# A change to a kernel

A Trainium2 kernel in raw Bass. Each change is traced through the code before it is run; then its result is given, and at the end why.

## The inputs

From the reference program:

~~~python
kernel_name = 'mk_flamingo_gated_d1_seqx_r2_70ffd4'
~~~

The reference program's inputs, by name, type and shape:

~~~text
x: float32 [2, 2048, 512]
ctx_1024: float32 [2, 128, 512]
g_xattn: float32 [1]
g_ffn: float32 [1]
L0_xattn_Wq: float32 [512, 512]
L0_xattn_Wk: float32 [512, 512]
L0_xattn_Wv: float32 [512, 512]
L0_xattn_Wo: float32 [512, 512]
L0_xattn_bq: float32 [512]
L0_xattn_bk: float32 [512]
L0_xattn_bv: float32 [512]
L0_xattn_bo: float32 [512]
L0_ffn_k0: bool [1024, 2048]
L0_ffn_k1: bool [2048, 2048]
L0_ffn_k2: bool [2048, 512]
L0_ffn_s0: float32 []
L0_ffn_s1: float32 []
L0_ffn_s2: float32 []
~~~

## The kernel

This version passes the check below. Parts that the changes do not touch are left out, as marked.

~~~python
from contextlib import ExitStack
import concourse.bass as bass
from concourse import mybir
P = 128
def gated_block_kernel(nc: bass.Bass, x, ctx, g_xattn, g_ffn, Wq, Wk, Wv, Wo, bq, bk, bv, bo,
                       k0, k1, k2, s0, s1, s2, out):
    f32, f16, f8 = mybir.dt.float32, mybir.dt.float16, mybir.dt.float8e5
    u8, u32 = mybir.dt.uint8, mybir.dt.uint32
    ALU = mybir.AluOpType
    ACT = mybir.ActivationFunctionType
    AX = mybir.AxisListType
    TOKENS, D = x.shape
    KEYS_ALL = ctx.shape[0]
    BATCHES = KEYS_ALL // P
    F = k1.shape[0]
    HEAD = 32
    HEADS = D // HEAD
    KT = D // P
    FT = F // P
    G = HEADS // 4
    CHUNK = 256
    TT = CHUNK // P
    CHUNKS = TOKENS // CHUNK
    PER_BATCH = CHUNKS // BATCHES
    U = G * TT
    VW = 2 * HEAD + 2
    EPS = 1e-5
    XS = 64.0
    HS = 32.0
    W0S = 2.0
    WS = 256.0
    VS = 16.0
    PS = 1024.0
    W1S = 2.0 ** -11
    OUTS = 4.0 / (HS / 2 * W1S)
    SCALE = HEAD ** -0.5
    PAIRS = FT // 2
    GROUPS = PAIRS // 2
    HALF = CHUNK // 2
    QW = 2 * P
    A_L11, A_L12, A_S4, A_L22, A_S1, A_S2, A_S3 = range(7)
    B_R11, B_R22, B_R21, B_T1, B_T3, B_T2, B_T4 = range(7)
    A, B, C = range(3)
    STEPS = [(A_L11, B_R11, A, True), (A_L12, B_R21, B, True), (A_S2, B_T2, A, False),
             (A_S1, B_T1, C, True), (A_S3, B_T3, A, False), (A_L22, B_T4, A, False),
             (A_S4, B_R22, C, False)]
    P1, P2, P6, P5, P7, P4, P3 = range(7)
    PLAIN = [(0, (0, 1)), (0, (2, 3)), (0, (4, 5)), (0, (6, 7)), (1, (0, 1, 2)), (1, (3, 4, 5)), (1, (6, 7))]
    PLAIN_ENDS = (3, 6)
    SLOTS = [("L0", i, 0) for i in range(PAIRS)] + [("L2P", GROUPS - 1, h) for h in range(2)]
    for q in range(GROUPS):
        SLOTS += [("L1", q, s) for s in (P1, P2, P6, P5, P7)]
        SLOTS += [("L2", q - 1, h) for h in range(2)] if q else []
        SLOTS += [("L1", q, s) for s in (P4, P3)]
    WEAVE = {}
    def weave(slot, kind, n, ahead=1):
        WEAVE.setdefault(slot, []).append((ahead, (kind, n)))
    for g, slot in enumerate((1, 3, 5, 7)):
        weave(slot, "Q", g)
        weave(slot, "QS", g)
    for g, slot in enumerate((3, 5, 13, 17)):
        weave(slot, "QL", g)
    for u in range(U):
        weave(10 + 2 * u, "S", u)
        weave(11 + 2 * u, "PS", u)
        weave(15 + 2 * u, "PV", u)
    for t in range(TT):
        weave(28 + 2 * t, "CT", t)
        weave(31 + 2 * t, "WO", t)
        weave(32 + 2 * t, "N2", t)
        weave(33 + 2 * t, "T2", t)
    weave(31, "LOAD", 0)
    for t in range(TT):
        weave(36 + t, "LN", t, 2)
        weave(38 + t, "N1", t, 2)
        weave(39 + t, "T1", t, 2)
    LOOP_ITEMS = [item for slot in sorted(WEAVE) for _, item in WEAVE[slot]]
    def woven(s, last=False):
        return [(ahead, item) for ahead, item in WEAVE.get(s, ()) if not (last and (ahead == 2 or item[0] == "LOAD"))]
    FIRST = [(0, (kind, n)) for kind, n in (
        ("CX", 0), ("CX", 1), ("LN", 0), ("LN", 1), ("N1", 0), ("N1", 1), ("K", 0), ("T1", 0), ("T1", 1), ("K", 1),
        ("K", 2), ("K", 3), ("KM", 0), ("CUT_Q", 0), ("CUT_Q", 1), ("CUT_Q", 2), ("CUT_Q", 3), ("SCALARS", 0),
        ("KM", 1), ("Q", 0), ("KM", 2), ("V", 0), ("S", 0), ("Q", 1), ("KM", 3))]
    BETWEEN = {1: [("XB", 0), ("XB", 1)], 2: [("Q", 2)], 4: [("K", 4), ("Q", 3)], 5: [("K", 5), ("CUT_O", 0)],
               6: [("K", 6), ("CUT_O", 1), ("W0", 0)], 7: [("K", 7), ("CUT_O", 2), ("W0", 1)],
               8: [("CUT_O", 3), ("W0", 2)], 9: [("W0", 3)]}
    for k in range(U + 2):
        FIRST += [(0, (kind, k + ahead)) for kind, ahead in (("S", 1), ("EX", 0), ("PV", -2)) if 0 <= k + ahead < U]
        FIRST += [(0, item) for item in BETWEEN.get(k, ())]
        FIRST += [(0, ("PT", k - 1))] if 0 <= k - 1 < U else []
    FIRST += [(0, ("CT", 0)), (0, ("CT", 1))]
    FIRST += [(1, (kind, t)) for kind in ("LN", "N1", "T1") for t in range(TT)]
    FIRST += [(0, item) for item in (("WO", 0), ("WO", 1), ("N2", 0), ("N2", 1))]
    LAST_V = [(0, ("V", 1))]
    FIRST_PE = FIRST + LAST_V + [(0, ("T2", 0)), (0, ("T2", 1))]
    FIRST += [(0, ("T2", 0)), (0, ("T2", 1))] + LAST_V
    FIRST_ITEMS = [item for a, item in FIRST if a == 0]
    LATE_WEIGHTS = ({0: (0, 0), 2: (0, 1), 4: (1, 0), 6: (0, 2), 8: (0, 3), 10: (2, 0), 11: (1, 1), 13: (1, 2),
                     15: (1, 3), 17: (0, 4), 18: (3, 0), 19: (2, 1), 21: (2, 2), 23: (2, 3), 27: (1, 4),
                     29: (3, 1), 31: (3, 2), 33: (3, 3), 36: (2, 4)}, {9: (3, 4)})
    ON_PE = ("Q", "S", "PV", "WO")
    LOOP_BANK = {item: 5 + n % 3 for n, item in enumerate(i for i in LOOP_ITEMS if i[0] in ON_PE)}
    KIND_BANKS = {"CX": (6, 7), "K": (6, 7), "Q": (6, 7), "V": (4, 4), "S": (0, 1), "PT": (2, 3), "PV": (4, 5),
                  "T1": (2, 3), "CT": (2, 3), "WO": (0, 1), "T2": (6, 7)}
    FIRST_BANK = {item: KIND_BANKS[item[0]][item[1] % 2] for item in FIRST_ITEMS if item[0] in KIND_BANKS}
    def user_before(items, bank, item):
        before = [i for i in items[:items.index(item)] if bank.get(i) == bank[item]]
        return before[-1] if before else None
    es = ExitStack()
    with es:
        def sb(name, shape, dt):
            return es.enter_context(nc.sbuf_tensor(name, shape, dt))
        def sem(name):
            return es.enter_context(nc.semaphore(name))
        def pair_of(name):
            return [sem(name + "0"), sem(name + "1")]
        W0 = sb("W0", [P, KT, F], f8)
        W1 = sb("W1", [P, GROUPS, 7, PAIRS, QW], f8)
        W2 = sb("W2", [P, FT, D], f8)
# ... lines 120 to 122 left out
        V = sb("V", [P, BATCHES, HEADS, VW], f16)
# ... lines 124 to 128 left out
        Y = sb("Y", [P, TT, D], f32)
        X = sb("X", [P, TT, D], f32)
        R = sb("R", [P, TT, D], f32)
# ... lines 132 to 140 left out
        PT = sb("PT", [P, 2, 8, P], f16)
# ... lines 142 to 169 left out
        KHL = F_flat[:, 0:KT * BATCHES * P].bitcast(f16).rearrange("p (a k n) -> p a k n", a=2, k=KT)
# ... lines 171 to 173 left out
        banks = [es.enter_context(nc.psum_tensor(f"bank{n}", [P, 512], f32)) for n in range(8)]
        q_dram = nc.dram_tensor("q_bounce", (G, 2, HEAD, 4, CHUNK), f16, kind="Internal").ap()
        k_dram = nc.dram_tensor("k_bounce", (2, HEAD, KT, 4, BATCHES * P), f16, kind="Internal").ap()
# ... lines 177 to 210 left out
        NU, NT, NG, NX = U, TT, G, 3 * TT
        NP, NL1, NC, NH, NL2 = PAIRS, 7 * GROUPS, 3 * GROUPS, 4 * GROUPS, 2 * GROUPS
        CUT = {"T1": 0, "CT": TT, "T2": 2 * TT}
        def nth(chunk, per_chunk, n):
            return chunk * per_chunk + (n + 1)
        def nth_sent(chunk, per_chunk, n, each=16):
            return ((chunk - 1) * (per_chunk // 2) + (n // 2 + 1)) * each
        tanh_x, tanh_f, _, fin_part, sgn0, _, h_scale, _, _, fin, wo_scale, abs0, abs1 = (
            c[:, n:n + 1] for n in range(13))
        def wait_apart(engine, semaphore, value):
            engine.wait_ge(semaphore, value)
            engine.nop(nofuse=True)
# ... lines 223 to 226 left out
        def by_rows(w):
            return w.rearrange("(k p) n -> p k n", p=P)
        def to_all(v, n):
            return v.rearrange("(a n) -> a n", a=1).to_broadcast([P, n])
        k1_rows = k1.rearrange("(k p) (a q n) -> q a p k n", p=P, a=2, q=GROUPS)
        def load_k1(engine, q):
            for a in range(2):
                engine.dma_start(
                    W1[:, q, 2 * a:2 * a + 2].rearrange("p b i n -> p (b i) n").bitcast(u32),
                    k1_rows[q, a]).then_inc(k1_in[q], 16)
        @block.sync
        def _(sp):
            def load(to, source, semaphore):
                sp.dma_start(to, source).then_inc(semaphore, 16)
# ... lines 241 to 266 left out
            def attend(item, a):
                kind, n = item
                if kind in CUT:
                    k = CUT[kind] + n
                    wait_apart(sp, xs_lo, nth(a - 1, NX, k))
                    if kind == "T1":
                        wait_apart(sp, wo_done, nth(a - 1, NT, NT - 1))
                    if kind == "CT":
                        wait_apart(sp, q_done, nth(a, NG, NG - 1))
                    if kind == "T2":
                        wait_apart(sp, l0_done, nth(a - 1, NP, NP - 1))
                    dst = hT if kind == "T2" else xT
                    sp.dma_start_transpose(dst[:, :, n * P:(n + 1) * P],
                                           xs[:, k % 2].rearrange("p h d -> p (h d)"))\
                      .then_inc(crossed[k % 2], 16)
                if kind == "QS":
                    sp.wait_ge(q_lo, nth(a, NG, n))
                    if a >= 2:
                        sp.wait_ge(q_stacked[n % 2], nth_sent(a - 1, NG, n, 32))
                    for hl in range(2):
                        sp.dma_start(q_dram[n, hl].rearrange("d j q -> j d q"), Qhl[:, n % 2, hl, :])\
                          .then_inc(q_kept[n % 2], 16)
                if kind == "QL":
                    sp.wait_ge(q_kept[n % 2], nth_sent(a, NG, n, 32))
                    if n >= 2:
                        sp.wait_ge(s_done, nth(a, NU, TT * (n - 2) + TT - 1))
                    else:
                        sp.wait_ge(s_done, nth(a - 1, NU, TT * (n + 2) + TT - 1))
                    for r in range(2):
                        sp.dma_start(Qst[64 * r:64 * r + 64, n % 2, :, :].rearrange("p j q -> p (j q)"),
                                     q_dram[n].rearrange("h d j q -> (h d) (j q)"))\
                          .then_inc(q_stacked[n % 2], 16)
                if kind == "PS":
                    wait_apart(sp, p_lo, nth(a, NU, n))
                    wait_apart(sp, pv_done, nth(a, NU, n - 2))
                    sp.dma_start_transpose(PT[:, n % 2], Phl[:, n % 2].rearrange("p h k -> p (h k)"))\
                      .then_inc(p_crossed[n % 2], 16)
                if kind == "LOAD":
                    sp.wait_ge(xb_ready, nth(a, NT, NT - 1))
                    sp.dma_start(Y_flat, x_v[a + 1]).then_inc(x_loaded, 16)
            def keep_x1(a):
                sp.wait_ge(x1_ready, nth(a, NT, NT - 1))
                sp.dma_start(R_flat, X_flat).then_inc(r_copied, 16)
            def store(f):
                sp.wait_ge(out_ready, nth(f, NT, NT - 1))
                sp.dma_start(out_v[f], R_flat).then_inc(out_stored, 16)
            for a, item in FIRST:
                if a == 1:
                    attend(item, 1)
            keep_x1(0)
            for f in range(CHUNKS - 1):
                for s, slot in enumerate(SLOTS):
                    for ahead, item in woven(s, f == CHUNKS - 2):
                        attend(item, f + ahead)
                    if f and slot == ("L2P", GROUPS - 1, 1):
                        store(f - 1)
                    if f and slot == ("L1", 0, P6):
                        sp.wait_ge(out_stored, nth(f - 1, 16, 15))
                        keep_x1(f)
            store(CHUNKS - 2)
            sp.wait_ge(out_stored, nth(CHUNKS - 2, 16, 15))
            keep_x1(CHUNKS - 1)
            for t in range(TT):
                sp.wait_ge(out_ready, nth(CHUNKS - 1, NT, t))
                sp.dma_start(out.rearrange("(c p t) d -> c p t d", p=P, t=TT)[CHUNKS - 1, :, t],
                             R[:, t, :]).then_inc(out_stored, 16)
            sp.wait_ge(out_stored, (CHUNKS - 1 + TT) * 16)
        @block.gpsimd
        def _(pool):
            pool.memset(ident[:, :], 0.0).then_inc(ident_zero, 1)
            pool.wait_ge(ident_zero, 1)
            pool.affine_select(out=ident[:, :], in_=ident[:, :], compare_op=ALU.not_equal, fill=1.0,
                               base=0, pattern=[[-1, P]], channel_multiplier=1).then_inc(ident_made, 1)
            pool.memset(halves[:, 0, :], -0.5).then_inc(half_made, 1)
            pool.memset(halves[:, 1, :], EPS).then_inc(half_made, 1)
            pool.memset(ones_mask[:, :], 0xbcbcbcbc).then_inc(masks_made, 1)
            pool.memset(eleventh_mask[:, :], 0x90909090).then_inc(masks_made, 1)
            pool.memset(V[:, :, :, :], 1.0).then_inc(v_ones, 1)
            def prepare(item):
                kind, n = item
# ... lines 347 to 351 left out
                if kind == "KM":
                    pool.wait_ge(head_made, 4)
                    for hl in range(2):
                        if hl == 0:
                            pool.wait_ge(k_hi, n + 1)
                        else:
                            pool.wait_ge(k_lo, n + 1)
                        pool.tensor_tensor(
# ... lines 360 to 363 left out
            def add_bias(a, t):
                pool.tensor_tensor(X[:, t, :], Y[:, t, :], bo_b[:, :], ALU.add).then_inc(xb_ready, 1)
            def attend(item, a):
                kind, n = item
                if item == ("LN", TT - 1):
                    pool.wait_ge(ln_mv, a + 1)
                    pool.tensor_tensor(var_eps[:, :], mv[:, :, 1], halves[:, 1, :], ALU.add).then_inc(ln_var, 1)
                    pool.wait_ge(ln_var, a + 1)
                    pool.tensor_tensor(rstd[:, :], var_eps[:, :], halves[:, 0, :], ALU.pow).then_inc(ln_rstd, 1)
                if kind == "WO":
                    w = slice(n, n + 1)
                    pool.wait_ge(wo_mv, nth(a, NT, n))
                    pool.tensor_tensor(var_eps[:, w], mv[:, w, 1], halves[:, 1, w], ALU.add).then_inc(wo_var, 1)
                    pool.wait_ge(wo_var, nth(a, NT, n))
                    pool.tensor_tensor(rstd[:, w], var_eps[:, w], halves[:, 0, w], ALU.pow).then_inc(wo_rstd, 1)
                if kind == "XB":
                    if n == 0:
                        pool.wait_ge(const_step, 5)
                        pool.wait_ge(x_loaded, 16)
                    add_bias(0, n)
                if kind == "CT" and a:
                    if n == 0:
                        pool.wait_ge(r_copied, nth(a - 1, 16, 15))
                        pool.wait_ge(n2_ready, nth(a - 1, NT, NT - 1))
                        pool.wait_ge(x_loaded, nth(a, 16, 15))
                    add_bias(a, n)
                if kind == "PV" and a:
                    g, t = divmod(n, TT)
                    pool.wait_ge(pv_scaled, nth(a, NU, n))
                    heads = attn[:, t, g * P:(g + 1) * P].rearrange("p (j d) -> p j d", j=4)
                    pool.tensor_tensor(heads, pvs[:, n % 2, :, 0:HEAD], pvs[:, n % 2, :, HEAD:2 * HEAD],
                                       ALU.add).then_inc(attn_ready, 1)
            pool.wait_ge(half_made, 2)
            for a, item in FIRST:
                prepare(item)
                attend(item, a)
            for f in range(CHUNKS - 1):
                for s in range(len(SLOTS)):
                    for ahead, item in woven(s, f == CHUNKS - 2):
                        attend(item, f + ahead)
        @block.scalar
        def _(act):
            def load(to, source, semaphore):
                act.dma_start(to, source).then_inc(semaphore, 16)
            with nc.allow_non_contiguous_dma(reason="two biases of 2 KiB, one feature per row"):
                load(bk_c[:, :], bk.rearrange("(k p) -> p k", p=P), bk_in)
                load(bq_c[:, :], bq.rearrange("(k p) -> p k", p=P), bq_in)
            for n, s in enumerate((g_xattn, g_ffn, s0, s1, s2)):
                load(scal[:, n:n + 1], to_all(s, 1), scalars_in)
            load(bo_b[:, :], to_all(bo, D), bo_in)
            load(bv_b, to_all(bv, D), bv_in)
            def prepare(item):
                kind, n = item
                if kind == "K":
                    b, m = divmod(n, KT)
                    act.wait_ge(k_float, n + 1)
                    nc.scalar.activation(KHL[:, 0, m, b * P:(b + 1) * P], Kf[n], ACT.Copy).then_inc(k_hi, 1)
                if kind == "V":
                    act.wait_ge(v_float, n + 1)
                    act.wait_ge(v_ones, 1)
                    nc.scalar.activation(V[:, n, :, 0:HEAD], Vf.rearrange("p (h d) -> p h d", h=HEADS),
                                         ACT.Copy, scale=VS).then_inc(v_hi, 1)
                if kind == "CUT_Q":
                    act.wait_ge(wq_in, 16)
                    nc.scalar.activation(Wq_hi[:, n, :], Wq_f[:, n, :], ACT.Copy, scale=WS).then_inc(wq_hi, 1)
                if kind == "CUT_O":
# ... lines 430 to 434 left out
            def exponents(n, a, bank):
                act.wait_ge(s_max, nth(a, NU, n))
                if a or n >= 2:
                    act.wait_ge(p_lo, nth(a, NU, n - 2))
                for j in range(4):
                    last = nc.scalar.activation(
                        Pf[:, n % 2, j * P:(j + 1) * P], bank[:, j * P:(j + 1) * P], ACT.Exp,
                        bias=nmax[:, n % 2, j:j + 1], scale=1.0)
                last.then_inc(p_ready, 1)
            def query_parts(n, a, bank):
# ... lines 445 to 455 left out
                nc.scalar.activation(Qhl[:, n % 2, 0, :], bank[:, 0:CHUNK], ACT.Identity,
                                     bias=bq_c[:, n:n + 1], scale=1 / (XS * WS))
                if a or n:
                    act.wait_ge(q_lo, nth(a, NG, n - 1))
                nc.scalar.activation(Qf[:, :], bank[:, 0:CHUNK], ACT.Identity, bias=bq_c[:, n:n + 1],
                                     scale=1 / (XS * WS)).then_inc(q_split, 1)
            def attend_first(item):
                kind, n = item
                bank = banks[FIRST_BANK[item]] if item in FIRST_BANK else None
                if kind in CUT:
                    act.wait_ge(first_turned, CUT[kind] + n + 1)
                    if kind == "CT":
                        act.wait_ge(q_done, NG)
                    if kind == "T2":
                        act.wait_ge(const_step, 3)
                    to, scale = (hT, h_scale) if kind == "T2" else (xT, XS if kind == "T1" else 1.0)
                    nc.scalar.activation(to[:, 0:KT, n * P:(n + 1) * P], bank.rearrange("p (k n) -> p k n", k=KT),
                                         ACT.Copy, scale=scale).then_inc(first_hi, 1)
# ... lines 474 to 483 left out
            def attend(item, a):
                kind, n = item
                bank = banks[LOOP_BANK[item]] if kind in ON_PE else None
                if kind in CUT:
                    k = CUT[kind] + n
                    if kind == "CT":
                        act.wait_ge(attn_ready, nth(a, NU, (G - 1) * TT + n))
                        source, scale = attn[:, n, :], 1.0
                    elif kind == "T1":
                        act.wait_ge(n1_ready, nth(a, NT, n))
                        source, scale = xn[:, n % 2, :], XS
                    else:
                        act.wait_ge(n2_ready, nth(a, NT, n))
                        source, scale = xn[:, n % 2, :], h_scale
                    if k >= 2:
                        act.wait_ge(crossed[k % 2], nth_sent(a, NX, k - 2))
                    elif a >= 2:
                        act.wait_ge(crossed[k % 2], nth_sent(a - 1, NX, k + NX - 2))
                    nc.scalar.activation(xs[:, k % 2, 0, :], source, ACT.Copy, scale=scale).then_inc(xs_hi, 1)
                if kind == "Q":
                    query_parts(n, a, bank)
                if kind == "S":
                    exponents(n, a, bank)
                if kind == "PS":
                    act.wait_ge(p_ready, nth(a, NU, n))
                    if a == 1 and n < 2:
                        act.wait_ge(v_lo, BATCHES)
                    if n >= 2:
                        act.wait_ge(p_crossed[n % 2], nth_sent(a, NU, n - 2))
                    elif a >= 2:
                        act.wait_ge(p_crossed[n % 2], nth_sent(a - 1, NU, n + NU - 2))
                    nc.scalar.activation(Phl[:, n % 2, 0, :], Pf[:, n % 2, :], ACT.Copy, scale=PS)\
                        .then_inc(p_hi, 1)
            def pair_hi(i, f):
                if f == 0:
                    act.wait_ge(l0_relu, nth(0, NP, i))
                    nc.scalar.activation(H0[:, 0, i, 0:4, :], Fp[:, i % 3, 0:4, :], ACT.Copy).then_inc(l0_hi, 1)
                    return
                act.wait_ge(l0_t, nth(f - 1, NP, i))
                if i == 0:
                    act.wait_ge(l1_done, nth(f - 1, NL1, NL1 - 1))
                nc.scalar.activation(H0[:, 0, i], Fp[:, i % 3, 1:8, :], ACT.Copy).then_inc(l0_hi, 1)
            def take(q, s, f, to, bank):
                act.wait_ge(l1_done, nth(f, NL1, 7 * q + s))
                nc.scalar.activation(to[:, :, :], banks[bank][:, 0:CHUNK].rearrange("p (j n) -> p j n", j=2),
                                     ACT.Copy).then_inc(l1_copy, 1)
            def h1_part(q, half, late, hl):
                return h1[:, q % 2, hl, 2 * half:2 * half + 2, late * HALF:(late + 1) * HALF]
            def plain_half(q, half):
                act.wait_ge(l1_done, nth(0, NL1, 7 * q + PLAIN_ENDS[half]))
                if q >= 2 and half == 0:
                    act.wait_ge(l2_done, 2 * (q - 2) + 2)
                nc.scalar.activation(h1[:, q % 2, 0, 2 * half:2 * half + 2, :],
                                     banks[half][:, :].rearrange("p (j n) -> p j n", j=2), ACT.Relu)\
                    .then_inc(h1_hi, 2)
            def feed(slot, f):
                kind, n, s = slot
                if kind == "L0":
                    if f == 0 and n == 0:
                        act.wait_ge(k_kept, 32)
                    act.wait_ge(l0_done, nth(f, NP, n))
                    if n >= 3:
                        act.wait_ge(l0_lo, nth(f, NP, n - 3))
                    elif f:
                        act.wait_ge(l0_lo, nth(f - 1, NP, n - 3 + (NP + 2 - n) // 3 * 3))
                    nc.scalar.activation(Fp[:, n % 3, 0:4, :],
                                         banks[n % 3][:, :].rearrange("p (b n) -> p b n", b=4), ACT.Relu)\
                        .then_inc(l0_relu, 1)
                    if n >= 1:
                        pair_hi(n - 1, f)
                if slot == ("L2P", GROUPS - 1, 0):
                    pair_hi(PAIRS - 1, f)
                if kind == "L1" and f == 0:
                    if s in PLAIN_ENDS:
                        plain_half(n, PLAIN_ENDS.index(s))
                    return
                if kind == "L1":
                    if s == P1:
                        take(n, s, f, C11, A)
                    if s == P2:
                        if n >= 2:
                            act.wait_ge(l2_done, nth(f, NL2, 2 * (n - 2) + 1))
                        else:
                            act.wait_ge(l2_done, nth(f - 1, NL2, 2 * (n + 2) + 1))
                        act.wait_ge(l1_sum, nth(f - 1, NC, 3 * n))
                        nc.scalar.activation(h1_part(n, 0, 1, 0), C11[:, :, :], ACT.Relu).then_inc(h1_hi, 1)
                    if s == P6:
                        if n > 0:
                            act.wait_ge(h1_lo, nth(f, NH, 4 * (n - 1) + 3))
                        elif f >= 2:
                            act.wait_ge(h1_lo, nth(f - 1, NH, 4 * GROUPS - 1))
                        take(n, s, f, C12, A)
                    if s == P7:
                        take(n, s, f, C22, A)
                        act.wait_ge(l1_sum, nth(f - 1, NC, 3 * n + 1))
                        nc.scalar.activation(h1_part(n, 1, 0, 0), C22[:, :, :], ACT.Relu).then_inc(h1_hi, 1)
                    if s == P4:
                        act.wait_ge(l1_done, nth(f, NL1, 7 * n + s))
                        nc.scalar.activation(h1_part(n, 1, 1, 0),
                                             banks[A][:, 0:CHUNK].rearrange("p (j n) -> p j n", j=2), ACT.Relu)\
                            .then_inc(h1_hi, 1)
                    if s == P3:
                        act.wait_ge(l1_sum, nth(f - 1, NC, 3 * n + 2))
                        nc.scalar.activation(h1_part(n, 0, 0, 0), C12[:, :, :], ACT.Relu).then_inc(h1_hi, 1)
            for a, item in FIRST:
                prepare(item)
                if a == 0:
                    attend_first(item)
                else:
                    attend(item, a)
            for f in range(CHUNKS):
                for s, slot in enumerate(SLOTS):
                    feed(slot, f)
                    if f < CHUNKS - 1:
                        for ahead, item in woven(s, f == CHUNKS - 2):
                            attend(item, f + ahead)
        @block.vector
        def _(dve):
            V_ = nc.vector
            def follow_scalars():
                dve.wait_ge(scalars_in, 5 * 16)
                V_.tensor_scalar(c[:, 2:4], scal[:, 2:4], 0.0, None, ALU.is_ge).then_inc(const_step, 1)
                dve.wait_ge(const_step, 1)
                V_.tensor_scalar(c[:, 4:6], c[:, 2:4], 2.0, -1.0, ALU.mult, ALU.add).then_inc(const_step, 1)
                dve.wait_ge(const_step, 2)
                dve.wait_ge(const_tanh, 1)
                V_.tensor_scalar(h_scale, sgn0, HS / W0S, None, ALU.mult)
                V_.tensor_scalar(wo_scale, tanh_x, 1 / (VS * WS), None, ALU.mult)
                V_.tensor_scalar(fin_part, tanh_f, scal[:, 4:5], OUTS, ALU.mult, ALU.mult)
                V_.tensor_tensor(c[:, 11:13], scal[:, 2:4], c[:, 4:6], ALU.mult).then_inc(const_step, 1)
                dve.wait_ge(const_step, 3)
                V_.tensor_scalar(fin, fin_part, abs0, abs1, ALU.mult, ALU.mult)\
                    .then_inc(const_step, 1)
                dve.wait_ge(bo_in, 16)
                V_.tensor_scalar(bo_b[:, :], bo_b[:, :], tanh_x, None, ALU.mult).then_inc(const_step, 1)
            def words(w):
                return w.bitcast(u32)
            def follow_sign():
                sign_bits = w1_mask[:, :]
                V_.tensor_scalar(sign_bits, scal[:, 3:4].bitcast(u32), 31, 7, ALU.logical_shift_right,
                                 ALU.logical_shift_left).then_inc(const_step, 1)
                for n, shift in enumerate((8, 16)):
# ... lines 626 to 634 left out
            def attend_first(item):
                kind, n = item
                bank = banks[FIRST_BANK[item]] if item in FIRST_BANK else None
                if kind in CUT:
                    dve.wait_ge(first_hi, CUT[kind] + n + 1)
                    to, scale = (hT, h_scale) if kind == "T2" else (xT, XS if kind == "T1" else 1.0)
                    V_.scalar_tensor_tensor(
                        out=to[:, KT:2 * KT, n * P:(n + 1) * P], in0=bank.rearrange("p (k n) -> p k n", k=KT),
# ... lines 643 to 649 left out
                if kind == "PV":
# ... lines 651 to 661 left out
                    V_.tensor_tensor(heads, pvs[:, n % 2, :, 0:HEAD], pvs[:, n % 2, :, HEAD:2 * HEAD], ALU.add)\
                        .then_inc(attn_ready, 1)
            def attend(item, a, first=False):
                kind, n = item
                of = FIRST_BANK if first else LOOP_BANK
                bank = banks[of[item]] if kind in ON_PE else None
                if kind == "LN":
                    if n == 0:
                        dve.wait_ge(x_loaded, nth(a, 16, 15))
                    V_.bn_stats(stats[:, n, :], Y[:, n, :]).then_inc(ln_step, 1)
                    if n == TT - 1:
# ... lines 673 to 675 left out
                        last.then_inc(ln_mv, 1)
                if kind == "N1":
                    if n == 0:
                        dve.wait_ge(ln_rstd, a + 1)
                    V_.tensor_scalar(xn[:, n, :], Y[:, n, :], mv[:, n, 0:1], rstd[:, n:n + 1],
                                     ALU.subtract, ALU.mult).then_inc(n1_ready, 1)
                if kind in CUT and not first:
                    k = CUT[kind] + n
                    dve.wait_ge(xs_hi, nth(a - 1, NX, k))
                    if kind == "CT":
                        V_.tensor_tensor(xs[:, k % 2, 1, :], attn[:, n, :], xs[:, k % 2, 0, :], ALU.subtract)\
                            .then_inc(xs_lo, 1)
                    else:
                        V_.scalar_tensor_tensor(
                            out=xs[:, k % 2, 1, :], in0=xn[:, n % 2, :], scalar=XS if kind == "T1" else h_scale,
                            in1=xs[:, k % 2, 0, :], op0=ALU.mult, op1=ALU.subtract).then_inc(xs_lo, 1)
                if kind == "Q":
# ... lines 693 to 699 left out
                if kind == "PS":
                    dve.wait_ge(p_hi, nth(a, NU, n))
                    V_.scalar_tensor_tensor(out=Phl[:, n % 2, 1, :], in0=Pf[:, n % 2, :], scalar=PS,
                                            in1=Phl[:, n % 2, 0, :], op0=ALU.mult, op1=ALU.subtract)\
                        .then_inc(p_lo, 1)
                if kind == "PV" and not first:
                    v = bank[:, :].rearrange("p (j n) -> p j n", j=4)
                    dve.wait_ge(pv_done, nth(a, NU, n))
# ... lines 708 to 728 left out
            def pair_lo(i, f):
                dve.wait_ge(l0_hi, nth(f, NP, i))
                rows, of = (slice(0, 4), slice(0, 4)) if f == 0 else (slice(0, 7), slice(1, 8))
                V_.tensor_tensor(H0[:, 1, i, rows, :], Fp[:, i % 3, of, :], H0[:, 0, i, rows, :], ALU.subtract)\
                    .then_inc(l0_lo, 1)
            def add(q, s, f, to, bank):
                dve.wait_ge(l1_done, nth(f, NL1, 7 * q + s))
                V_.tensor_tensor(to[:, :, :], banks[bank][:, 0:CHUNK].rearrange("p (j n) -> p j n", j=2),
                                 to[:, :, :], ALU.add).then_inc(l1_sum, 1)
            def h1_part(q, half, late, hl):
                return h1[:, q % 2, hl, 2 * half:2 * half + 2, late * HALF:(late + 1) * HALF]
            def h1_rest(q, n, f, half, late, source):
                dve.wait_ge(h1_hi, nth(f, NH, 4 * q + n))
                V_.scalar_tensor_tensor(out=h1_part(q, half, late, 1), in0=source, scalar=0.0,
                                        in1=h1_part(q, half, late, 0), op0=ALU.max, op1=ALU.subtract)\
                    .then_inc(h1_lo, 1)
            def plain_rest(q, half):
                dve.wait_ge(h1_hi, 4 * q + 2 * half + 2)
                V_.scalar_tensor_tensor(out=h1[:, q % 2, 1, 2 * half:2 * half + 2, :],
                                        in0=banks[half][:, :].rearrange("p (j n) -> p j n", j=2), scalar=0.0,
                                        in1=h1[:, q % 2, 0, 2 * half:2 * half + 2, :], op0=ALU.max,
                                        op1=ALU.subtract).then_inc(h1_lo, 2)
            def feed(slot, f):
                kind, n, s = slot
                if kind == "L0":
                    if f:
                        Fi = Fp[:, n % 3]
                        dve.wait_ge(l0_relu, nth(f, NP, n))
                        V_.tensor_tensor(Fi[:, 4:6, :], Fi[:, 1:3, :], Fi[:, 0:1, :].to_broadcast([P, 2, HALF]),
                                         ALU.subtract).then_inc(l0_step, 1)
                        dve.wait_ge(l0_step, nth(f - 1, 2 * NP, 2 * n))
                        V_.tensor_tensor(Fi[:, 6, :], Fi[:, 5, :], Fi[:, 1, :], ALU.add).then_inc(l0_step, 1)
                        dve.wait_ge(l0_step, nth(f - 1, 2 * NP, 2 * n + 1))
                        V_.tensor_tensor(Fi[:, 7, :], Fi[:, 3, :], Fi[:, 6, :], ALU.subtract).then_inc(l0_t, 1)
                    if n >= 1:
                        pair_lo(n - 1, f)
                if slot == ("L2P", GROUPS - 1, 0):
                    pair_lo(PAIRS - 1, f)
                if kind == "L1" and f == 0:
                    if s == PLAIN_ENDS[0] + 1:
                        plain_rest(n, 0)
                    if s == PLAIN_ENDS[1]:
                        plain_rest(n, 1)
                    return
                if kind == "L1":
                    if s == P2:
                        dve.wait_ge(l1_copy, nth(f - 1, NC, 3 * n))
                        add(n, s, f, C11, B)
                    if s == P6:
                        h1_rest(n, 0, f, 0, 1, C11[:, :, :])
                    if s == P7:
                        dve.wait_ge(l1_copy, nth(f - 1, NC, 3 * n + 2))
                        add(n, s, f, C22, C)
                        h1_rest(n, 1, f, 1, 0, C22[:, :, :])
                    if s == P4:
                        h1_rest(n, 2, f, 1, 1, banks[A][:, 0:CHUNK].rearrange("p (j n) -> p j n", j=2))
                    if s == P3:
                        dve.wait_ge(l1_copy, nth(f - 1, NC, 3 * n + 1))
                        add(n, s, f, C12, C)
                        h1_rest(n, 3, f, 0, 0, C12[:, :, :])
            def finish(f):
                dve.wait_ge(r_copied, nth(f, 16, 15))
                for t in range(TT):
                    dve.wait_ge(l2_last, nth(f, NT, t))
                    V_.scalar_tensor_tensor(out=R[:, t, :], in0=banks[3 + t][:, :], scalar=fin,
                                            in1=R[:, t, :], op0=ALU.mult, op1=ALU.add)\
                        .then_inc(out_ready, 1)
# ... lines 796 to 842 left out
            def weight_step(q, step):
# ... lines 844 to 850 left out
                if step == 1:
                    dve.wait_ge(w1_signs, q + 1)
                    V_.tensor_tensor(Wg[:, A_S3], L11, L21, ALU.subtract, saturate=False).then_inc(made, 1)
                if step == 2:
                    V_.scalar_tensor_tensor(out=Wg[:, A_S1], in0=L21, scalar=-1.0, in1=L22, op0=ALU.mult,
                                            op1=ALU.subtract, saturate=False).then_inc(made, 1)
                if step == 3:
                    dve.wait_ge(made, 1)
                    V_.tensor_tensor(Wg[:, A_S2], L22, Wg[:, A_S3], ALU.subtract, saturate=False).then_inc(made, 1)
                if step == 4:
                    dve.wait_ge(made, 3)
                    dve.wait_ge(l1_done, nth(0, NL1, 7 * q + 6))
                    V_.tensor_tensor(Wg[:, A_S4], L12, Wg[:, A_S2], ALU.subtract, saturate=False).then_inc(made, 1)
            def last_weights():
                dve.wait_ge(k2_in, 16)
                dve.wait_ge(masks_made, 2)
                w2 = words(W2[:, :, :].rearrange("p k n -> p (k n)"))
                V_.tensor_scalar(w2, w2, 7, ones_mask[:, :], ALU.logical_shift_left, ALU.bitwise_xor)\
                    .then_inc(w2_made, 1)
            V_.memset(own_head[:, :], 0.0).then_inc(head_zero, 1)
            dve.wait_ge(head_zero, 1)
            for j in range(4):
                V_.memset(own_head[j * HEAD:(j + 1) * HEAD, j:j + 1], 1.0).then_inc(head_made, 1)
            for a, item in FIRST:
                prepare(item)
                if a == 0:
                    attend_first(item)
                attend(item, a, a == 0)
            for f in range(CHUNKS):
                for s, slot in enumerate(SLOTS):
                    feed(slot, f)
                    if f < 2 and s in LATE_WEIGHTS[f]:
                        weight_step(*LATE_WEIGHTS[f][s])
                    if f == 0 and s == 12:
                        last_weights()
                    if f and slot == ("L2P", GROUPS - 1, 1):
                        finish(f - 1)
                    if f < CHUNKS - 1:
                        for ahead, item in woven(s, f == CHUNKS - 2):
                            attend(item, f + ahead)
            finish(CHUNKS - 1)
        @block.tensor
        def _(pe):
            mm, turn = nc.tensor.matmul, nc.tensor.transpose
            def released(item, a):
                kind, n = item
                if kind in CUT:
                    return first_lo, CUT[kind] + n + 1
                return {"CX": (ctx_taken, n + 1), "K": (k_float, n + 1), "V": (v_float, n + 1), "PT": (p_lo, n + 1),
                        "Q": (q_split, nth(a, NG, n)), "S": (p_ready, nth(a, NU, n)),
                        "PV": (pv_scaled, nth(a, NU, n)), "WO": (x1_ready, nth(a, NT, n))}[kind]
            def turn_four(bank, of, semaphore):
                for k in range(4):
                    last = turn(bank[:, k * P:(k + 1) * P], of(k), ident[:, :])
                last.then_inc(semaphore, 1)
            def begin(item):
                kind, n = item
                if item not in FIRST_BANK:
                    return
                bank = banks[FIRST_BANK[item]]
                before = user_before(FIRST_ITEMS, FIRST_BANK, item)
                if before is not None:
                    pe.wait_ge(*released(before, 0))
                if kind == "CX":
                    if n == 0:
                        pe.wait_ge(ident_made, 1)
# ... lines 917 to 927 left out
                if kind == "V":
# ... lines 929 to 933 left out
                    last.then_inc(v_done, 1)
                if kind == "T1":
                    pe.wait_ge(n1_ready, n + 1)
                    turn_four(bank, lambda k: xn[:, n, k * P:(k + 1) * P], first_turned)
# ... lines 938 to 946 left out
                if kind == "Q":
                    if n == 0:
                        pe.wait_ge(wq_lo, KT)
                        pe.wait_ge(first_lo, CUT["T1"] + TT)
                    queries(n, bank)
                if kind == "S":
# ... lines 953 to 969 left out
            def queries(n, bank):
                for k in range(KT):
                    w_h, w_l = (w[:, k, n * P:(n + 1) * P] for w in (Wq_hi, Wq_lo))
                    mm(bank[:, 0:CHUNK], w_h, xT[:, k, :], start=k == 0, stop=False)
                    mm(bank[:, 0:CHUNK], w_h, xT[:, KT + k, :], start=False, stop=False)
                    last = mm(bank[:, 0:CHUNK], w_l, xT[:, k, :], start=False, stop=k == KT - 1)
                last.then_inc(q_done, 1)
            def weighted(n, bank, batch):
                g, t = divmod(n, TT)
                for j in range(4):
                    o, v = bank[:, j * P:j * P + VW - 1], V[:, batch, 4 * g + j, 0:VW - 1]
                    mm(o, PT[:, n % 2, j, :], v, start=True, stop=False)
                    last = mm(o, PT[:, n % 2, 4 + j, :], v, start=False, stop=True)
                last.then_inc(pv_done, 1)
            def projected(n, bank):
                for k in range(KT):
                    c_h, c_l = (xT[:, KT * hl + k, n * P:(n + 1) * P] for hl in range(2))
                    mm(bank[:, :], c_h, Wo_hi[:, k, :], start=k == 0, stop=False)
                    mm(bank[:, :], c_h, Wo_lo[:, k, :], start=False, stop=False)
                    last = mm(bank[:, :], c_l, Wo_hi[:, k, :], start=False, stop=k == KT - 1)
                last.then_inc(wo_done, 1)
            def attend(item, a):
                kind, n = item
                if kind not in ON_PE:
                    return
                batch = a // PER_BATCH
                before, since = user_before(LOOP_ITEMS, LOOP_BANK, item), a
                if before is None and a >= 2:
                    before, since = [i for i in LOOP_ITEMS if LOOP_BANK.get(i) == LOOP_BANK[item]][-1], a - 1
                if before is not None:
                    pe.wait_ge(*released(before, since))
                bank = banks[LOOP_BANK[item]]
                if kind == "Q":
                    if n == 0:
                        pe.wait_ge(crossed[0], nth_sent(a, NX, 0))
                        pe.wait_ge(crossed[1], nth_sent(a, NX, 1))
                    queries(n, bank)
                if kind == "S":
                    g, t = divmod(n, TT)
                    if n == 0 and a == 1:
                        pe.wait_ge(k_stacked, 64)
                    if t == 0:
                        pe.wait_ge(q_stacked[g % 2], nth_sent(a, NG, g, 32))
                    for j in range(4):
                        last = mm(bank[:, j * P:(j + 1) * P], Qst[:, g % 2, j, t * P:(t + 1) * P],
                                  Kst[:, 4 * g + j, batch, :], start=True, stop=True)
                    last.then_inc(s_done, 1)
                if kind == "PV":
                    pe.wait_ge(p_crossed[n % 2], nth_sent(a, NU, n))
                    weighted(n, bank, batch)
                if kind == "WO":
                    pe.wait_ge(crossed[n % 2], nth_sent(a, NX, TT + n))
                    projected(n, bank)
            def plain_product(q, s):
# ... lines 1024 to 1030 left out
                for i in pairs:
                    if q == 0:
                        pe.wait_ge(l0_lo, i + 1)
                    for j in range(2):
                        o = banks[half][:, j * CHUNK:(j + 1) * CHUNK]
                        for b in range(2):
                            w = W1[:, q, 2 * half + b, i, j * P:(j + 1) * P]
                            mm(o, w, H0[:, 0, i, 2 * b:2 * b + 2, :], start=i == j == b == 0, stop=False,
                               skip_group_check=True)
                            last = mm(o, w, H0[:, 1, i, 2 * b:2 * b + 2, :], start=False,
                                      stop=i == PAIRS - 1 and b == 1, skip_group_check=True)
                last.then_inc(l1_done, 1)
            def feed(slot, f):
                kind, n, s = slot
                if kind == "L0":
                    if n == 0 and f == 0:
                        pe.wait_ge(w0_made, KT)
                        pe.wait_ge(first_lo, NX)
                    if n == 0 and f:
                        for t in range(TT):
                            pe.wait_ge(crossed[t % 2], nth_sent(f, NX, 2 * TT + t))
                    if n >= 3:
                        pe.wait_ge(l0_relu, nth(f, NP, n - 3))
                    if n < 2 and f == 1:
                        pe.wait_ge(h1_lo, nth(0, NH, NH - 1))
                    if n < 2 and f >= 2:
                        pe.wait_ge(h1_lo, nth(f - 1, NH, NH - 2))
                    if n == 2 and f >= 2:
                        pe.wait_ge(l1_sum, nth(f - 2, NC, NC - 1))
                    for half in range(2):
                        o = banks[n % 3][:, half * CHUNK:(half + 1) * CHUNK]
                        for k in range(KT):
                            tile = n + half * PAIRS
                            w = W0[:, k, tile * P:(tile + 1) * P]
                            mm(o, w, hT[:, k, :], start=k == 0, stop=False)
                            last = mm(o, w, hT[:, KT + k, :], start=False, stop=k == KT - 1)
                    last.then_inc(l0_done, 1)
                if kind == "L1" and f == 0:
                    plain_product(n, s)
                    return
                if kind == "L1":
                    a_of, b_of, bank, opens = STEPS[s]
                    if f == 1 and s == P1:
                        pe.wait_ge(w1_made[n], 4)
                    if s == P1 and n == 0:
                        pe.wait_ge(l0_relu, nth(f, NP, NP - 2))
                    if s == P1 and n > 0:
                        pe.wait_ge(h1_lo, nth(f, NH, 4 * (n - 1) + 2))
                    if s == P2 and n > 0:
                        pe.wait_ge(l1_sum, nth(f - 1, NC, 3 * (n - 1)))
                    if s == P6:
                        pe.wait_ge(l1_copy, nth(f - 1, NC, 3 * n))
                    if s == P5 and n > 0:
                        pe.wait_ge(l1_sum, nth(f - 1, NC, 3 * (n - 1) + 2))
                    if s == P7:
                        pe.wait_ge(l1_copy, nth(f - 1, NC, 3 * n + 1))
                    if s == P4:
                        pe.wait_ge(l1_copy, nth(f - 1, NC, 3 * n + 2))
                    if s == P3:
                        pe.wait_ge(l1_sum, nth(f - 1, NC, 3 * n + 1))
                    for i in range(PAIRS):
                        if s == P1 and n == 0:
                            pe.wait_ge(l0_lo, nth(f, NP, i))
                        for j in range(2):
                            o = banks[bank][:, j * HALF:(j + 1) * HALF]
                            w = W1[:, n, a_of, i, j * P:(j + 1) * P]
                            first = opens and i == 0 and j == 0
                            mm(o, w, H0[:, 0, i, b_of, :], start=first, stop=False, skip_group_check=True)
                            last = mm(o, w, H0[:, 1, i, b_of, :], start=False, stop=i == PAIRS - 1,
                                      skip_group_check=True)
                    last.then_inc(l1_done, 1)
            def second_feed(q, h, f, once=False):
                if h == 0:
                    wait_apart(pe, h1_lo, nth(f, NH, 4 * q + 3))
                if q == 0 and h == 0 and once:
                    pe.wait_ge(w2_made, 1)
                    pe.wait_ge(v_float, BATCHES)
                if q == 0 and h == 0 and not once:
                    wait_apart(pe, out_ready, nth(f - 1, NT, NT - 1))
                for t in range(TT):
                    for jj in range(2):
                        w2 = W2[:, 2 * q + jj + h * PAIRS, :]
                        hi, lo = (h1[:, q % 2, hl, 2 * h + jj, t * P:(t + 1) * P] for hl in range(2))
                        mm(banks[3 + t][:, :], hi, w2, start=q == 0 and h == 0 and jj == 0, stop=False)
                        last = mm(banks[3 + t][:, :], lo, w2, start=False,
                                  stop=q == GROUPS - 1 and h == 1 and jj == 1)
                    if q == GROUPS - 1 and h == 1:
                        last.then_inc(l2_last, 1)
                if not (q == GROUPS - 1 and h == 1):
                    last.then_inc(l2_done, 1)
                else:
                    pe.nop(nofuse=True).then_inc(l2_done, 1)
            for a, item in FIRST_PE:
                if a == 0:
                    begin(item)
            for f in range(CHUNKS):
                for s, slot in enumerate(SLOTS):
                    kind, q, h = slot
                    feed(slot, f)
                    if kind == "L2":
                        second_feed(q, h, f, f == 0)
                    if kind == "L2P" and f:
                        second_feed(q, h, f - 1)
                    if f < CHUNKS - 1:
                        for ahead, item in woven(s, f == CHUNKS - 2):
                            attend(item, f + ahead)
            for h in range(2):
                second_feed(GROUPS - 1, h, CHUNKS - 1)
_INS = ["x", "ctx_1024", "g_xattn", "g_ffn", "L0_xattn_Wq", "L0_xattn_Wk", "L0_xattn_Wv", "L0_xattn_Wo",
        "L0_xattn_bq", "L0_xattn_bk", "L0_xattn_bv", "L0_xattn_bo", "L0_ffn_k0", "L0_ffn_k1",
        "L0_ffn_k2", "L0_ffn_s0", "L0_ffn_s1", "L0_ffn_s2"]
def kernel(**inputs):
    import numpy as _np
    import concourse.bacc as _bacc
    from concourse import mybir as _mybir
    from concourse.bass_utils import run_bass_kernel_spmd as _run
    nc = _bacc.Bacc("TRN2", target_bir_lowering=False, num_devices=1)
    arrays, args = {}, []
    for name in _INS:
        a = _np.ascontiguousarray(inputs[name])
        if a.ndim == 3:
            a = a.reshape(-1, a.shape[-1])
        if a.ndim == 0:
            a = a.reshape(1)
        if a.dtype == _np.bool_:
            a = a.view(_np.uint32)
        arrays[f"in_{name}_dram"] = a
        args.append(nc.dram_tensor(f"in_{name}_dram", a.shape, _mybir.dt.from_np(a.dtype),
                                   kind="ExternalInput").ap())
    shape = inputs["x"].shape
    out = nc.dram_tensor("out_dram", (shape[0] * shape[1], shape[2]), _mybir.dt.float32,
                         kind="ExternalOutput").ap()
    gated_block_kernel(nc, *args, out)
    r = _run(nc, [arrays], core_ids=[0])
    return r.results[0]["out_dram"].reshape(shape)
~~~

## The check

Each version is built for the chip and then run in the instruction-level simulator with its race detector on. The run must end, and the outputs must be finite and agree with the reference within bounds. A version can fail by a data race, a semaphore race, a deadlock, NaN or inf, wrong values, a read of memory that it has not written, or a refusal by the build. The simulator fills memory that was never written with NaN and refuses most reads of bytes that still belong to an earlier tile.

## Change 1, to the kernel above

~~~diff
--- before.py
+++ after.py
@@ -75,8 +75,15 @@
         weave(38 + t, "N1", t, 2)
         weave(39 + t, "T1", t, 2)
     LOOP_ITEMS = [item for slot in sorted(WEAVE) for _, item in WEAVE[slot]]
-    def woven(s, last=False):
-        return [(ahead, item) for ahead, item in WEAVE.get(s, ()) if not (last and (ahead == 2 or item[0] == "LOAD"))]
+    LATER = 3
+    WEAVE_0 = {slot + LATER: items for slot, items in WEAVE.items()}
+    for t in range(TT):
+        for kind, slot in (("LN", 0), ("N1", t), ("T1", t)):
+            WEAVE_0.setdefault(slot, []).append((1, (kind, t)))
+    def woven(s, f):
+        last = f == CHUNKS - 2
+        return [(ahead, item) for ahead, item in (WEAVE if f else WEAVE_0).get(s, ())
+                if not (last and (ahead == 2 or item[0] == "LOAD"))]
     FIRST = [(0, (kind, n)) for kind, n in (
         ("CX", 0), ("CX", 1), ("LN", 0), ("LN", 1), ("N1", 0), ("N1", 1), ("K", 0), ("T1", 0), ("T1", 1), ("K", 1),
         ("K", 2), ("K", 3), ("KM", 0), ("CUT_Q", 0), ("CUT_Q", 1), ("CUT_Q", 2), ("CUT_Q", 3), ("SCALARS", 0),
@@ -89,7 +96,6 @@
         FIRST += [(0, item) for item in BETWEEN.get(k, ())]
         FIRST += [(0, ("PT", k - 1))] if 0 <= k - 1 < U else []
     FIRST += [(0, ("CT", 0)), (0, ("CT", 1))]
-    FIRST += [(1, (kind, t)) for kind in ("LN", "N1", "T1") for t in range(TT)]
     FIRST += [(0, item) for item in (("WO", 0), ("WO", 1), ("N2", 0), ("N2", 1))]
     LAST_V = [(0, ("V", 1))]
     FIRST_PE = FIRST + LAST_V + [(0, ("T2", 0)), (0, ("T2", 1))]
@@ -316,7 +322,7 @@
             keep_x1(0)
             for f in range(CHUNKS - 1):
                 for s, slot in enumerate(SLOTS):
-                    for ahead, item in woven(s, f == CHUNKS - 2):
+                    for ahead, item in woven(s, f):
                         attend(item, f + ahead)
                     if f and slot == ("L2P", GROUPS - 1, 1):
                         store(f - 1)
@@ -399,7 +405,7 @@
                 attend(item, a)
             for f in range(CHUNKS - 1):
                 for s in range(len(SLOTS)):
-                    for ahead, item in woven(s, f == CHUNKS - 2):
+                    for ahead, item in woven(s, f):
                         attend(item, f + ahead)
         @block.scalar
         def _(act):
@@ -595,7 +601,7 @@
                 for s, slot in enumerate(SLOTS):
                     feed(slot, f)
                     if f < CHUNKS - 1:
-                        for ahead, item in woven(s, f == CHUNKS - 2):
+                        for ahead, item in woven(s, f):
                             attend(item, f + ahead)
         @block.vector
         def _(dve):
@@ -886,7 +892,7 @@
                     if f and slot == ("L2P", GROUPS - 1, 1):
                         finish(f - 1)
                     if f < CHUNKS - 1:
-                        for ahead, item in woven(s, f == CHUNKS - 2):
+                        for ahead, item in woven(s, f):
                             attend(item, f + ahead)
             finish(CHUNKS - 1)
         @block.tensor
@@ -1132,7 +1138,7 @@
                     if kind == "L2P" and f:
                         second_feed(q, h, f - 1)
                     if f < CHUNKS - 1:
-                        for ahead, item in woven(s, f == CHUNKS - 2):
+                        for ahead, item in woven(s, f):
                             attend(item, f + ahead)
             for h in range(2):
                 second_feed(GROUPS - 1, h, CHUNKS - 1)
~~~

### Trace

1. The diff, hunk by hunk.
 - Hunk 1 replaces `woven(s, last)` by `woven(s, f)` and adds `LATER = 3` and `WEAVE_0`. `WEAVE_0` is `WEAVE` moved three slots later, plus LN, N1 and T1 of chunk 1 at slots 0 and 1. It sets the issue order for f = 0 on all engines, and so touches Y, stats, mv, rstd, xn, xs and xT.
 - Hunk 2 removes the six `(1, ...)` items LN, N1, T1 from `FIRST`.
 - Hunks 3 to 7 pass `f` at the SP, Pool, ACT, DVE and PE call sites.

2. Sizes. `banks` hold 512 fp32 and WO writes a whole bank with a D-wide row, so D = 512, KT = 4, HEADS = 16, G = 4, TT = 2, U = 8. `PLAIN` covers pairs 0..7, so PAIRS = 8 and GROUPS = 4. `SLOTS` has 8 + 2 + 4·7 + 3·2 = 44 entries, 0..43.

3. Does any shifted item fall off the end? The latest key in `WEAVE` is T1 of t = 1, at 39 + 1 = 40, and it becomes 43. The last PV goes from 29 to 32, the last WO from 33 to 36, the last T2 from 35 to 38. Slot 43 exists, so nothing is lost.

4. Does `WEAVE_0` alter `WEAVE`? The lists are shared objects, since the comprehension copies only keys. The smallest shifted key is 1 + 3 = 4. The appends go to keys 0 and 1, which `setdefault` creates as new lists, so `WEAVE` keeps its contents. `LOOP_ITEMS` and `LOOP_BANK` are built from `WEAVE`, whose relative order equals that of the shifted part; ON_PE items keep their banks 5..7.

5. The order inside the new lists. The loop is `for t in range(TT): for kind, slot in (("LN", 0), ("N1", t), ("T1", t))`.
 - t = 0 appends LN 0, N1 0, T1 0, all to slot 0.
 - t = 1 appends LN 1 to slot 0, then N1 1 and T1 1 to slot 1.
 Slot 0 is therefore [LN 0, N1 0, T1 0, LN 1]. The removed line ran kinds outermost: LN 0, LN 1, N1 0, N1 1, T1 0, T1 1. In the new list N1 0 stands before LN 1. Does N1 0 need anything that LN 1 produces?

6. DVE at f = 0, s = 0, a = 0 + 1 = 1. `feed` for L0 with f = 0 and n = 0 issues nothing. `weight_step(0, 0)` runs next (its lines are left out). Then `attend` takes the four items.
 - LN 0: `dve.wait_ge(x_loaded, nth(a, 16, 15))` is 16 + 16 = 32, the second load; then `bn_stats` for n = 0. `n == TT - 1` is false, so no `ln_mv` increment.
 - N1 0: `if n == 0: dve.wait_ge(ln_rstd, a + 1)`, which asks for 2.
 - LN 1, which comes later in this same stream, holds `last.then_inc(ln_mv, 1)` under `if n == TT - 1`. Three lines of that aggregation are left out, but the increment and its guard are printed.

7. Who raises `ln_rstd` to 2? The printed incrementing line is in Pool `attend`, under `item == ("LN", TT - 1)`: `pool.wait_ge(ln_mv, a + 1)`, then the add, the wait on `ln_var`, then the `pow` with `.then_inc(ln_rstd, 1)`. In `FIRST` this item now occurs once, with a = 0, leaving `ln_mv` = 1 and `ln_rstd` = 1. WO uses `wo_rstd`, another semaphore. For a = 1 Pool waits `ln_mv >= 2`. That second increment is in DVE's LN 1, behind DVE's wait for `ln_rstd >= 2`. The cycle is DVE N1 0 → Pool `pow` → DVE LN 1 → DVE N1 0. It lies in each engine's own program order; the Trainium skill's PSUM page calls the VectorE queue strict FIFO, so LN 1 cannot pass the blocked instruction.

8. Could the filter in `woven` spare it? It drops only ahead == 2 or LOAD, and only on the last f. The slot 0 items have ahead = 1 and stay in every case. The ordinary loop places LN at 36 and 37 and N1 at 38 and 39, so only `WEAVE_0` has the inversion.

9. What the others do meanwhile. ACT at slot 0 finishes the relu of L0 0, then T1 0 waits `n1_ready >= nth(1, 2, 0)` = 3, while `FIRST` leaves 2. ACT stops. PE issues L0 for n = 0, 1, 2 and at n = 3 waits `l0_relu >= 1`, which is met; at n = 4 it waits for 2 and stops. SP at T1 0 waits `xs_lo >= nth(0, 6, 0)` = 1, which needs that ACT copy, so SP stops too. No engine can release DVE.

10. Are there earlier faults from the removal? In `FIRST`, N2 now follows WO with no N1 of chunk 1 between; the N2 lines are left out, so its waits are not decided here. The new N1 writes to `xn` come after DVE's T2 steps, which wait for `first_hi`, and ACT raises that only after `first_turned`, that is, after PE read `xn`; that reuse is ordered. The T1 crossing on SP still waits `wo_done >= 2` before overwriting `xT`, and `wo_done` is met by the prologue. `keep_x1(0)` now comes ahead of T1 on SP and waits only `x1_ready >= 2`, which the prologue's WO gives. The printed lines show no race ahead of the stop.

11. Forecast. The cycle between `ln_rstd` and `ln_mv` at f = 0, slot 0 holds on every schedule, because it follows from list order alone. The unseen N2 waits are only a possibility beside it. The expected first failure is a deadlock, with DVE held at `dve.wait_ge(ln_rstd, 2)`.

Verdict before the run: it deadlocks (chance of passing: 2 in 100).

### Result

The version deadlocked.

~~~text
DeadlockException: Deadlock detected!
simulate(): machine quiescent with 55 timeline(s) still parked — deadlock:
  core 0 I-10333: parked on SemWait { wait: SyncWait { sync_type: semaphore, id: 193, ant_name: Some("l0_relu"), wait_mode: sem_ge_imm, wait_value: Some(2), wait_reg: None }, receive_overhead_ns: 29 }
  core 0 I-1784: 
~~~

## Trying a fix

Step 7 found the cycle: DVE waits `ln_rstd >= 2` ahead of LN 1, whose `ln_mv` Pool needs. The message's `l0_relu`, value 2, is PE's L0 n = 4 from step 9; the text is cut after that. Kinds must run outermost, as in the removed line.

~~~diff
--- before.py
+++ after.py
@@ -78,7 +78,7 @@
     LATER = 3
     WEAVE_0 = {slot + LATER: items for slot, items in WEAVE.items()}
-    for t in range(TT):
-        for kind, slot in (("LN", 0), ("N1", t), ("T1", t)):
-            WEAVE_0.setdefault(slot, []).append((1, (kind, t)))
+    for kind, step in (("LN", 0), ("N1", 1), ("T1", 1)):
+        for t in range(TT):
+            WEAVE_0.setdefault(step * t, []).append((1, (kind, t)))
     def woven(s, f):
         last = f == CHUNKS - 2
~~~

Slot 0 becomes LN 0, LN 1, N1 0, T1 0, and slot 1 N1 1, T1 1, so `ln_mv` reaches 2 before DVE waits for `ln_rstd`. The slots chosen by the change stay, as does the count of items. Shifted order and buffer reuse match later chunks in the printed lines. The risk left is a hidden wait in N2 or `weight_step`, or an omitted alias; it weighs little. Chance of passing: 85 in 100.

The patched version passed the check.

The patched version passed, which confirms the list order as the cause; it was not run on a chip. The patch cures the fault and keeps the new slots, `LATER` and the shortened `FIRST`. It adds no wait, and no other printed list has the inversion. "Kinds must run outermost" is too strong: LN 1 only has to precede N1 0, so a separate LN loop placed first would also do.

## Why change 1 failed

The deciding rule comes from the code: a wait must not precede, in its own engine's stream, the increment on which that wait depends, even when the dependence runs through another engine. Before the change, the kind-outermost line in `FIRST` protected chunk 1, and LN at 36 and 37 before N1 at 38 protected later chunks. A chip would hang too, since the sequencer would wait on a semaphore nothing can raise; not run.

The trace in hindsight. The forecast was right, by the true cause: steps 5, 7 and 9 decide the case and hold. One clause of step 10 misleads: it says that N2 "now" follows WO with no N1 of chunk 1 between, but the removed items stood before WO, so none stood between them in the original either. The forecast does not rest on it. Step 10 left the N2 waits open; the patched version, which keeps the removal from `FIRST`, shows that they cause no failure in the simulator.

To carry over. When work items are regrouped into per-slot lists that every engine walks in order, write out each slot's list and check that, where an engine's wait depends on an increment of its own, directly or through another engine, the item that increments, here the last LN, stands before the item that waits. Swapping the item loop with the kind loop can reverse them.
